# A change to a kernel

A Trainium2 kernel in Tile. Each change is traced through the code before it is run; then its result is given, and at the end why.

## The inputs

From the reference program:

~~~python
kernel_name = 'mk_flamingo_gated_d2_seqx_r4_b9a48d'
~~~

The reference program's inputs, by name, type and shape:

~~~text
x: float32 [16, 112, 256]
ctx_1024: float32 [16, 375, 256]
g_xattn: float32 [2]
g_ffn: float32 [2]
L0_xattn_Wq: float32 [16, 256, 16]
L0_xattn_bq: float32 [16, 16]
L0_xattn_Wk: float32 [16, 256, 16]
L0_xattn_bk: float32 [16, 16]
L0_xattn_Wv: float32 [16, 256, 16]
L0_xattn_bv: float32 [16, 16]
L0_xattn_Wo: float32 [256, 256]
L0_xattn_bo: float32 [256]
L0_ffn_router_w: float32 [256, 14]
L0_ffn_rms_w: float32 [14, 256]
L0_ffn_w1: float32 [14, 256, 512]
L0_ffn_w2: float32 [14, 512, 256]
L0_ffn_rms_w_s: float32 [2, 256]
L0_ffn_w1_s: float32 [2, 256, 512]
L0_ffn_w2_s: float32 [2, 512, 256]
L1_xattn_Wq: float32 [256, 256]
L1_xattn_bq: float32 [256]
L1_xattn_Wk: float32 [256, 256]
L1_xattn_bk: float32 [256]
L1_xattn_Wv: float32 [256, 256]
L1_xattn_bv: float32 [256]
L1_xattn_Wo: float32 [256, 256]
L1_xattn_bo: float32 [256]
L1_ffn_router_w: float32 [4, 256]
L1_ffn_rn_g: float32 [256]
L1_ffn_rn_b: float32 [256]
L1_ffn_w1: float32 [4, 256, 512]
L1_ffn_ln_g: float32 [4, 512]
L1_ffn_ln_b: float32 [4, 512]
L1_ffn_w2: float32 [4, 512, 256]
L1_ffn_on_g: float32 [256]
L1_ffn_on_b: float32 [256]
~~~

## The kernel

This version passes the check below. Parts that the changes do not touch are left out, as marked.

~~~python
from contextlib import ExitStack
import concourse.bass as bass
import concourse.tile as tile
from concourse import mybir
from concourse.masks import make_identity
from concourse._compat import with_exitstack
F32 = mybir.dt.float32
I32 = mybir.dt.int32
AF = mybir.ActivationFunctionType
ALU = mybir.AluOpType
AX = mybir.AxisListType
PSUM = bass.MemoryType.PSUM
P = 128
B, TQ, S, D = 16, 112, 375, 256
KD = D // P
N = B * TQ
NT = N // P
SC = 125
NSC = S // SC
NH, HD = 16, 16
HP = 32
NQ = 4
ER, ES = 14, 2
HID = 512
# ... lines 25 to 30 stand in the diff
TILES1 = 2 * NR + E1 - 1
WR = KD * HID + KH * D + KD
WR1 = KD * HID + KH * D + 2 * KH
EPS = 1e-5
RMS_EPS = 1.1920929e-07
COLS = {}
_n = 0
for _name, _w in (
    ("bq0", NQ), ("bk0", KD), ("bv0", KD),
    ("bq1", KD), ("bk1", KD), ("bv1", KD),
    ("rms", ES * KD), ("rn_g", KD), ("rn_b", KD),
):
    COLS[_name] = _n
    _n += _w
NCOLS = _n
NROWS = 4 * D + 4
@with_exitstack
def tile_flamingo(
    ctx: ExitStack, tc: tile.TileContext,
    x, ctxT, ctxN, wq0, wk0, wv0, wo0, wq1, wk1, wv1, wo1, cols, rows,
    router0, router1, wr, wr1, w1s, w2s, out,
):
    nc = tc.nc
    const = ctx.enter_context(tc.tile_pool(name="const", bufs=1))
    keep = ctx.enter_context(tc.tile_pool(name="keep", bufs=1))
    wpool = ctx.enter_context(tc.tile_pool(name="wpool", bufs=6))
    work = ctx.enter_context(tc.tile_pool(name="work", bufs=3))
    dense = ctx.enter_context(tc.tile_pool(name="dense", bufs=2))
# ... lines 59 to 64 left out
    x_sb = keep.tile([P, NT, D], F32, tag="x", name="x_sb")
    x_t = x.rearrange("(i p) d -> p i d", p=P)
    ctx_pool = ctx.enter_context(tc.tile_pool(name="ctxp", bufs=4))
# ... lines 68 to 82 left out
    rows_sb = dense.tile([P, KH, 4 * P], F32, tag="hT", name="rows_sb").rearrange("p m t -> p (m t)")
    nc.sync.dma_start(out=rows_sb[:, :NROWS], in_=rows.to_broadcast([P, NROWS]))
    tokens_in(nc.sync, 8, 6)
    wo0_sb = load(wo0, [P, KD, D], "wo0")
    router0_sb = load(router0, [P, KD, ER], "router0")
    router1_sb = load(router1, [P, KD, E1], "router1")
# ... lines 89 to 99 left out
    bits_i = const.tile([P, 2], I32, tag="bits_i", name="bits_i")
# ... lines 101 to 117 left out
    revi = const.tile([P, ER], F32, tag="revi", name="revi")
    for e in range(ER):
        nc.gpsimd.memset(revi[:, e : e + 1], float(ER - e))
# ... lines 121 to 127 left out
    marks_i = const.tile([P, 48], I32, tag="marks_i", name="marks_i")
# ... lines 129 to 131 left out
    below_e = const.tile([P, 2, ER, ER], F32, tag="below_e", name="below_e")
    for h, (value, op) in enumerate(((float(P), ALU.is_gt), (1.0, ALU.is_ge))):
        nc.gpsimd.memset(below_e[:, h, :, :], value)
        nc.gpsimd.affine_select(
            out=below_e[:, h, :, :], in_=below_e[:, h, :, :], pattern=[[1, ER], [-1, ER]],
# ... lines 137 to 140 left out
    lanes_i = const.tile([P, P], I32, tag="lanes_i", name="lanes_i")
# ... lines 142 to 144 left out
    tokens_i = const.tile([P, NT], I32, tag="tokens_i", name="tokens_i")
    nc.gpsimd.iota(tokens_i, pattern=[[P, NT]], base=0, channel_multiplier=1)
    tokens = const.tile([P, NT], F32, tag="tokens", name="tokens")
    nc.vector.tensor_copy(tokens, tokens_i)
    dram = ctx.enter_context(tc.tile_pool(name="dram", bufs=1, space=bass.MemoryType.DRAM))
    xn_rows = dram.tile([N, D], F32, tag="xn_rows", name="xn_rows")
    yg = dram.tile([TILES0 * P, D], F32, tag="yg", name="yg")
    xn1_rows = dram.tile([NR * P, D], F32, tag="xn1_rows", name="xn1_rows")
    yg1 = dram.tile([TILES1 * P, D], F32, tag="yg1", name="yg1")
# ... lines 154 to 162 left out
    def stats_of(mv, i, src):
        st = work.tile([P, 6], F32, tag="bnst", name="bnst")
        nc.vector.bn_stats(st, src)
        nc.vector.bn_aggr(mv[:, i, :], st)
    def small(name, w=NT):
        return work.tile([P, w], F32, tag=name, name=name, bufs=2)
# ... lines 169 to 174 left out
    def transposed(pool, tag, mv, scale):
        xT = keep.tile([P, KD, N], F32, tag="xT", name="xT")
        for i in range(0, NT, 2):
            pt = pool.tile([P, KD, 2, P], F32, tag=tag, name="ptx")
            for j in range(2):
                xn = work.tile([P, D], F32, tag="xn1", name="xn", bufs=2)
# ... lines 181 to 190 left out
    def at_once(parts):
        while True:
            try:
                next(parts)
            except StopIteration as end:
                return end.value
    def two_largest(wk, lg, e, nt):
        sh = [P, nt, e]
        def full(name, shape=sh):
            return wk.tile(shape, F32, tag=f"{name}{e}_{nt}", name=name, bufs=1)
        ohs, tmp, left = full("ohs", [P, nt, 2, e]), full("tmp"), full("left")
        rev = revi[:, ER - e : ER].unsqueeze(1).to_broadcast(sh)
        tops = []
        for r in range(2):
            top, first = full(f"top{r}", [P, nt]), full(f"first{r}", [P, nt])
            tops.append(top)
            nc.vector.tensor_reduce(top, lg, AX.X, ALU.max)
            nc.vector.tensor_tensor(tmp, lg, bc(top, sh), ALU.is_equal)
            nc.vector.tensor_tensor(tmp, tmp, rev, ALU.mult)
            nc.vector.tensor_reduce(first, tmp, AX.X, ALU.max)
            nc.vector.tensor_tensor(ohs[:, :, r, :], tmp, bc(first, sh), ALU.is_equal)
            if r == 0:
                nc.vector.scalar_tensor_tensor(left, ohs[:, :, 0, :], -3e38, lg, ALU.mult, ALU.add)
                lg = left
                yield
        return ohs, tops
    def gates_of(wk, lg, tops, e, nt, tiny, scale, powers=False):
# ... lines 218 to 220 left out
        total = wk.tile([P, nt], F32, tag=f"gs{e}_{nt}", name="gs", bufs=1)
        g, second = both[:, :n].rearrange("p (i e) -> p i e", e=e), both[:, n:]
        nc.vector.tensor_tensor(g, lg, bc(tops[0], sh), ALU.subtract)
        nc.vector.tensor_sub(second, tops[1], tops[0])
        if powers:
            yield
# ... lines 227 to 229 left out
        yield
        nc.vector.tensor_reduce(total, g, AX.X, ALU.add)
        nc.vector.scalar_tensor_tensor(total, total, tiny, second, ALU.mult, ALU.add)
        nc.vector.tensor_scalar(total, total, 1.0, None, ALU.add)
        nc.vector.reciprocal(total, total)
        if scale is not None:
            nc.vector.tensor_scalar(total, total, scale, None, ALU.mult)
        gates = keep.tile([P, nt, 2], F32, tag=f"gates{e}_{nt}", name="gates")
        nc.vector.tensor_copy(gates[:, :, 0], total)
        nc.vector.tensor_mul(gates[:, :, 1], second, total)
        return gates
    def places(wk, pool, tag, ohs, e, n, nt=NT):
        def full(name, shape, dtype=F32):
            return wk.tile(shape, dtype, tag=f"{name}{e}", name=name, bufs=1)
        both = full("both", [P, nt + 1, e])
        nc.gpsimd.memset(both[:, nt, :], 0.0)
        nc.vector.tensor_add(both[:, :nt, :], ohs[:, :, 0, :], ohs[:, :, 1, :])
        yield
        before = pool.tile([P, nt + 1, e], F32, tag=tag, name="before")
        nc.tensor.matmul(before, below, both, start=True, stop=False)
# ... lines 250 to 252 left out
                before[:, i + 1 :, :], ones, both[:, i : i + 1, :].to_broadcast(sh),
                start=False, stop=(i == nt - 1),
            )
        yield
        own_i = full("own_i", [P, e], I32)
        nc.vector.tensor_scalar(own_i, before[:, nt, :], float(P - 1), None, ALU.add)
        nc.vector.tensor_scalar(own_i, own_i, 7, None, ALU.arith_shift_right)
        own = full("own", [P, e])
        nc.vector.tensor_copy(own, own_i)
        sh = [P, 2, e, e]
        up = full("up", sh)
        nc.vector.tensor_tensor(
            up, own.unsqueeze(1).unsqueeze(1).to_broadcast(sh), below_e[:, :, :e, :e], ALU.mult
        )
        ends = full("ends", [P, 2, e])
        nc.vector.tensor_reduce(ends, up, AX.X, ALU.add)
        past = full("past", [P, n, e])
        nc.vector.tensor_tensor(
            past, ends[:, 1:2, :].to_broadcast([P, n, e]), bc(marks[:, :n], [P, n, e]), ALU.is_le
# ... lines 272 to 280 stand in the diff
        )
        sh = [P, nt, 2, e]
        nc.vector.tensor_tensor(ohs, ohs, spot.unsqueeze(2).to_broadcast(sh), ALU.mult)
        at = full("at", [P, nt, 2])
        nc.vector.tensor_reduce(at, ohs, AX.X, ALU.add)
        at_i = keep.tile([P, nt, 2], I32, tag=f"at_i{e}", name="at_i")
        nc.vector.tensor_copy(at_i, at)
        return at_i
    def takers(wk, pool, tag, at_i, e, n, nt=NT, gates=None, room=None):
        def full(name, shape, dtype=F32):
            return wk.tile(shape, dtype, tag=f"{name}{e}", name=name, bufs=1)
        parts = []
        for name, op, by in (("lane", ALU.bitwise_and, P - 1), ("tile", ALU.arith_shift_right, 7)):
            t_i = full(f"{name}_i", [P, nt, 2], I32)
            nc.vector.tensor_scalar(t_i, at_i, by, None, op)
            t = full(name, [P, nt, 2])
            nc.vector.tensor_copy(t, t_i)
            parts.append(t)
        lane, tile_ = parts
        yield
        kinds = 1 if gates is None else 2
        if room is None:
            number = full("number", [P, nt, 2, kinds * n])
            heres = [full(f"here{j}", [P, 4, 2, P]) for j in range(2)]
# ... lines 305 to 319 left out
        if gates is not None:
            nc.gpsimd.tensor_tensor(number[:, :, :, n:], own, bc(gates, sh), ALU.mult)
        yield
# ... lines 323 to 325 left out
        yield
        pn = pool.tile([P, kinds * n], F32, tag=tag, name="pn")
        def matched(i):
            w = min(4, nt - i)
            here = heres[i // 4 % 2][:, :w]
            sh = [P, w, 2, P]
            nc.vector.tensor_tensor(
                here, lanes.unsqueeze(1).unsqueeze(1).to_broadcast(sh),
                bc(lane[:, i : i + w, :], sh), ALU.is_equal,
            )
            return here
        def summed(i, here):
            for j in range(min(4, nt - i)):
                for r in range(2):
                    nc.tensor.matmul(
                        pn, here[:, j, r, :], number[:, i + j, r, :],
                        start=(i + j == 0 and r == 0), stop=(i + j == nt - 1 and r == 1),
                    )
        here = matched(0)
        for i in range(0, nt, 4):
            yield
            after = matched(i + 4) if i + 4 < nt else None
# ... lines 348 to 354 stand in the diff
        of_rows = full("of_rows", [P, n])
        nc.vector.tensor_copy(of_rows, pn[:, n:])
        return taker, of_rows
    def mv_tile(name):
        return work.tile([P, NT, 2], F32, tag="mv", name=name, bufs=2)
    def add_bias_rows(j):
        for i in range(NT):
            nc.gpsimd.tensor_add(x_sb[:, i, :], x_sb[:, i, :], rowsg[:, j, :])
    def out_proj(pool, tag, i, oT, wo_sb, g, mv):
        po = pool.tile([P, D], F32, tag=tag, name="po")
        for k in range(KD):
            nc.tensor.matmul(
                po, oT[:, k, i * P : (i + 1) * P], wo_sb[:, k, :],
                start=(k == 0), stop=(k == KD - 1),
            )
        nc.vector.scalar_tensor_tensor(
            x_sb[:, i, :], po, tg[:, g : g + 1], x_sb[:, i, :], ALU.mult, ALU.add
        )
        stats_of(mv, i, x_sb[:, i, :])
    blocks = [(t, min(4, NT - t)) for t in range(0, NT, 4)]
    mv0, mv1 = mv_tile("mv0"), mv_tile("mv1")
    def by_token(name):
        return keep.tile([P, NT], F32, tag=name, name=name)
    rstd0, rstd1, ms1, rt1, sc1 = (by_token(n) for n in ("rstd0", "rstd1", "ms1", "rt1", "sc1"))
    lg0 = keep.tile([P, NT, ER], F32, tag="lg0", name="lg0")
    def shared_weights(e):
        w = wpool.tile([P, WR1], F32, tag="w", name="w_sb")
        a = w[:, : KD * HID].rearrange("p (k h) -> p k h", k=KD)
        nc.sync.dma_start(out=a, in_=w1s[e].rearrange("(k p) h -> p k h", p=P))
        c = w[:, KD * HID : KD * HID + KH * D].rearrange("p (k d) -> p k d", k=KH)
# ... lines 385 to 389 left out
    def hidden_rows():
        return dense.tile([P, KH, 4 * P], F32, tag="hT", name="hT")
    def hidden_piece(new_bank, hT, e, t0, n, m):
# ... lines 393 to 399 left out
        nc.scalar.activation(hT[:, m, : n * P], ph, AF.Silu)
    def output_piece(new_bank, hT, e, t0, j):
        c, i = both[e][1], t0 + j
        py = new_bank()[:, :D]
        for m in range(KH):
            nc.tensor.matmul(
                py, hT[:, m, j * P : (j + 1) * P], c[:, m, :],
                start=(m == 0), stop=(m == KH - 1),
            )
        nc.vector.scalar_tensor_tensor(
            x_sb[:, i, :], py, tg[:, 2:3], x_sb[:, i, :], ALU.mult, ALU.add
        )
    with tc.tile_pool(name="a0", bufs=2) as a0, tc.tile_pool(
        name="a0_s", bufs=1, space=PSUM
    ) as ps_s, tc.tile_pool(name="a0_t", bufs=1, space=PSUM) as ps_t:
        oT = keep.tile([P, KD, N], F32, tag="oT", name="oT0")
        xT = keep.tile([P, KD, N], F32, tag="xT", name="xT")
# ... lines 417 to 427 left out
        def single(j):
            return ps_t.tile([P, 512], F32, tag=f"t{j}", name=f"pt{j}")
# ... lines 430 to 480 left out
        def normed0(i):
            xns[i] = work.tile([P, 2, D], F32, tag="xnp", name="xnp", bufs=2)
# ... lines 483 to 595 left out
        def normed1(i):
            xns[i] = work.tile([P, D], F32, tag="xn1", name="xn1", bufs=2)
# ... lines 598 to 603 left out
            pt = bank()[:, :D].rearrange("p (k t) -> p k t", k=KD)
            for k in range(KD):
                nc.tensor.transpose(pt[:, k, :], xn[:, k * P : (k + 1) * P], ident)
            nc.scalar.copy(xT[:, :, i * P : (i + 1) * P], pt)
        def logits(i):
            pr = bank()[:, :ER]
            for k in range(KD):
                nc.tensor.matmul(
                    pr, xT[:, k, i * P : (i + 1) * P], router0_sb[:, k, :],
                    start=(k == 0), stop=(k == KD - 1),
                )
            nc.scalar.activation(lg0[:, i, :], pr, AF.Identity, scale=rt1[:, i : i + 1])
        quads = [(b, c) for b in range(B) for c in range(NQ)]
        last = len(quads)
        side = {}
        def at(step, where, f, *args):
            side.setdefault((step, where), []).append((f, args))
        hT = hidden_rows()
        pieces = [(hidden_piece, (bank, hT, 0, *blocks[0], m)) for m in range(KH)]
# ... lines 623 to 629 stand in the diff
        at(10, 3, shared_weights, 1)
        for i in (0, 2):
            at(4 + i // 2, 3, biased, i)
        for i, n in ((4, 2), (6, 6), (8, 14), (10, 18), (12, 22)):
            at(n, 3, measured, i)
            at(n + 2, 3, normed0, i)
            at(n + 3, 1, turned, i)
            at(n + 3, 3, biased, i)
        at(0, 1, queries, 0, 1)
        at(0, 2, values, 0, 0)
        for b in range(B):
            n0 = b * NQ
            if b + 2 < B:
                at(n0, 0, context, b + 2)
            at(n0, 0, keys, b, 1)
            at(n0, 2, values, b, 1)
            at(n0 + 1, 0, values, b, 2)
            if b + 1 < B:
                at(n0 + 2, 0, keys, b + 1, 0)
# ... lines 649 to 653 left out
        for i in range(NT):
# ... lines 655 to 677 left out
        place.update(at=1)
        turned(0)
        turned(2)
        place.update(at=0)
        queries(0, 0)
        pTs = {}
        def beside(n, where):
            place.update(at=where, n=0)
            for f, args in side.get((n, where), ()):
                f(*args)
        for n in range(max(side)[0] + 1):
            place["pair"] = {}
            if n < last:
                scores(n)
            beside(n, 0)
            if n - 2 in pTs:
                apply(n - 2, pTs.pop(n - 2))
            beside(n, 1)
            beside(n, 2)
            if n < last:
                maxima(n)
            if 0 < n <= last:
                pTs[n - 1] = turned_scores(n - 1)
            beside(n, 3)
# ... lines 702 to 726 stand in the diff
                nc.vector.tensor_scalar(
                    xgT[:, k, :], px[:, k, :], w[:, WR - KD + k : WR - KD + k + 1], None, ALU.mult
                )
            return w, xgT
        def routed_hidden(w, xgT):
            a = w[:, : KD * HID].rearrange("p (k h) -> p k h", k=KD)
            ph = ps_h.tile([P, KH, P], F32, tag="h", name="phr")
            for m in range(KH):
                for k in range(KD):
                    nc.tensor.matmul(
# ... lines 737 to 743 stand in the diff
            c = w[:, KD * HID : KD * HID + KH * D].rearrange("p (k d) -> p k d", k=KH)
# ... lines 745 to 753 stand in the diff
            return ps_y.tile([P, D], F32, tag="y", name="py")
        def run(units, after=lambda n: None):
            prev = None
            for n, (e, t0, w) in enumerate([*units, (None, None, None)]):
                if e is not None:
                    hT = hidden_rows()
                    for m in range(KH):
                        hidden_piece(h_bank, hT, e, t0, w, m)
                if prev is not None:
                    for j in range(prev[3]):
                        output_piece(y_bank, *prev[:3], j)
                if e is not None:
                    after(n)
                prev = (hT, e, t0, w)
        units = [(e, t0, w) for t0, w in blocks for e in range(ES)]
        first, rest = [units[2], units[1], units[3]], units[4:]
        found = {}
        def route(n):
            if n == 0:
# ... lines 773 to 798 stand in the diff
    written.enter_context(tc.manual_schedule())
    with tc.tile_pool(name="a1", bufs=2) as a1, tc.tile_pool(
        name="a1_mm", bufs=3, space=PSUM
    ) as ps_mm, tc.tile_pool(name="a1_s", bufs=2, space=PSUM) as ps_s, tc.tile_pool(
        name="a1_t", bufs=1, space=PSUM
    ) as ps_t, tc.tile_pool(name="a1_o", bufs=2, space=PSUM) as ps_o:
        xs = keep.tile([P, KD, N], F32, tag="oT", name="xT1")
        rows_c = {}
        def context_rows(b):
            rows_c[b] = a1.tile([SC, NSC, D], F32, tag="ctxn", name="ctxn_sb", bufs=4)
            nc.sync.dma_start(out=rows_c[b], in_=ctxN[:, b])
        def product(name, left, right):
            t = pre.tile([P, KD, D], F32, tag=name, name=name)
            for c in range(KD):
                pw = ps_mm.tile([P, D], F32, tag="mm", name="pw")
                for k in range(KD):
                    nc.tensor.matmul(
                        pw, left[:, k, c * P : (c + 1) * P], right[:, k, :],
                        start=(k == 0), stop=(k == KD - 1),
# ... lines 818 to 838 left out
        def y_bank():
            return ps_o.tile([P, 512], F32, tag="av", name="py")
        ys = {}
        def fetch(i):
            for r in range(2):
                y = a1.tile([P, D], F32, tag="yb", name="yb", bufs=8)
                nc.gpsimd.indirect_dma_start(
                    out=y, out_offset=None, in_=yg,
                    in_offset=bass.IndirectOffsetOnAxis(ap=at_i[:, i, r : r + 1], axis=0),
                )
                ys[i, r] = y
        def combine(i):
            for r in range(2):
                nc.vector.scalar_tensor_tensor(
                    x_sb[:, i, :], ys.pop((i, r)), gates[:, i, r : r + 1], x_sb[:, i, :],
# ... lines 854 to 858 left out
        def normed2(i):
            xns[i] = work.tile([P, D], F32, tag="xn1", name="xn2", bufs=2)
# ... lines 861 to 875 left out
        def hidden(u):
            hTs[u] = hidden_rows()
            for m in range(KH):
                yield hidden_piece, (h_bank, hTs[u], *rest[u], m)
        def output(u):
            for j in range(rest[u][2]):
                yield output_piece, (y_bank, hTs[u], *rest[u][:2], j)
        def tick(c):
            if c + 3 < NT:
                fetch(c + 3)
            if c < NT:
                combine(c)
            if 0 <= c - 1 < NT:
                normed2(c - 1)
            if 0 <= c - 2 < NT:
# ... lines 891 to 918 left out
        oT = keep.tile([P, KD, N], F32, tag="xT", name="oT1")
# ... lines 920 to 966 left out
        def turn1(p):
            pp = ps_t.tile([SC, NSC, TQ], F32, tag="t", name="ppT")
# ... lines 969 to 995 left out
        rg = pre.tile([P, KD, E1], F32, tag="rg", name="rg")
# ... lines 997 to 1000 left out
        pb = ps_mm.tile([P, E1], F32, tag="mm", name="pb")
# ... lines 1002 to 1005 left out
        rbias = pre.tile([P, E1], F32, tag="rbias", name="rbias")
        nc.vector.tensor_copy(rbias, pb)
        lg1 = keep.tile([P, NT, E1], F32, tag="lg1", name="lg1")
        rstd3, inv3 = by_token("rstd3"), by_token("inv3")
        f1 = several.enter_context(tc.tile_pool(name="f1", bufs=2))
# ... lines 1011 to 1013 left out
        dense_tiles = [*range(R0), *range(R0 + NR, NT)]
        own_x, acc = {}, {}
        for i, (w, half, k) in zip(dense_tiles, spare):
            own_x[i] = w[:, :, half]
            acc[i] = (wv0_sb if w is wk0_sb else wo0_sb)[:, k, :]
# ... lines 1019 to 1024 left out
        def normed3(i):
            xns[i] = work.tile([P, D], F32, tag="xn1", name="xn3", bufs=2)
# ... lines 1027 to 1030 left out
            if i not in own_x:
                r = i - R0
                nc.sync.dma_start(out=xn1_rows[r * P : (r + 1) * P, :], in_=xns[i])
            nc.gpsimd.tensor_add(x_sb[:, i, :], x_sb[:, i, :], rowsg[:, 3, :])
        def turned3(i):
# ... lines 1036 to 1041 left out
            else:
                xrs[i] = f1.tile([P, KD, P], F32, tag="xr", name="xr")
            nc.scalar.copy(xrs[i], pt)
        def logits3(i):
            pr = ps_mm.tile([P, E1], F32, tag="mm", name="pr1")
# ... lines 1047 to 1053 left out
        late = {}
        def at(step, where, f, *args):
            late.setdefault((step, where), []).append((f, args))
        def beside(step, where):
            for f, args in late.get((step, where), ()):
                f(*args)
        for i in range(NT):
            n = -(-(i + 1) * P // TQ) + 1
            at(n, 1, project1, i)
            at(n, 1, measured3, i)
            at(n + 1, 0, normed3, i)
            at(n + 1, 1, turned3, i)
            at(n + 2, 0, logits3, i)
        mv4 = mv_tile("mv4")
        units = [(e, i) for e in range(E1) for i in dense_tiles[:R0]]
        ahead = len(units)
        units += [(None, t) for t in range(TILES1)]
        units += [(e, i) for i in dense_tiles[R0:] for e in range(E1)]
        weights, loads = {}, []
# ... lines 1073 to 1086 stand in the diff
            else:
                nc.sync.dma_start(out=w, in_=wr1[e])
        rows_in, xgs, hs, zs, h1s, asked = {}, {}, {}, {}, {}, set()
        def rows_tile(name):
            return a1.tile([P, NSC, D], F32, tag="ctxn", name=name, bufs=4)[:, 0, :]
        room = {name: hidden_rows() for name in ("z", "h")}
        def turn_of(name, u):
            return room[name][:, units.index(u) % KH, :]
        def rows_for(u):
            if u[0] is None and u not in asked:
                asked.add(u)
                g = ctx_pool.tile([P, KD, S], F32, tag="ctx", name="xg1_sb")[:, 0, :D]
# ... lines 1099 to 1105 stand in the diff
        def unit_in(u):
            px = ps_t.tile([P, KD, P], F32, tag="t", name="px1")
            g = rows_in.pop(u)
            for k in range(KD):
                nc.tensor.transpose(px[:, k, :], g[:, k * P : (k + 1) * P], ident)
            xgs[u] = f1.tile([P, KD, P], F32, tag="xgT1", name="xgT1", bufs=3)
            nc.scalar.copy(xgs[u], px)
        def unit_hidden(u):
            w, x_u = weights[key_of(u)], xgs.pop(u) if u[0] is None else xrs[u[1]]
            ph = ps_mm.tile([P, HID], F32, tag="mm", name="ph1")
            for k in range(KD):
                nc.tensor.matmul(
                    ph, x_u[:, k, :], w[:, k * HID : (k + 1) * HID],
                    start=(k == 0), stop=(k == KD - 1),
                )
            mvh = f1.tile([P, 1, 2], F32, tag="mvh", name="mvh", bufs=4)
            stats_of(mvh, 0, ph)
            r = f1.tile([P, 2], F32, tag="rh", name="rh", bufs=4)
            nc.scalar.activation(r[:, 0:1], mvh[:, 0, 1:2], AF.Sqrt, bias=eps)
            hs[u] = ph, mvh, r
        def unit_normed(u):
# ... lines 1127 to 1129 left out
            if u[0] is None:
# ... lines 1131 to 1139 left out
        def unit_turn(u):
            w, z = weights[key_of(u)], zs.pop(u)
            pt = ps_o.tile([P, KH, P], F32, tag="av", name="ptz")
            for m in range(KH):
                nc.tensor.transpose(pt[:, m, :], z[:, m * P : (m + 1) * P], ident)
            hT = turn_of("h", u).rearrange("p (m t) -> p m t", m=KH)
            c = KD * HID + KH * D
            for m in range(KH):
                nc.scalar.activation(
                    hT[:, m, :], pt[:, m, :], AF.Relu,
                    bias=w[:, c + KH + m : c + KH + m + 1], scale=w[:, c + m : c + m + 1],
                )
            h1s[u] = hT
        def unit_out(u):
            (e, i), w, hT = u, weights[key_of(u)], h1s.pop(u)
            py = ps_s.tile([P, D], F32, tag="s", name="py1")
            for m in range(KH):
                c = KD * HID + m * D
                nc.tensor.matmul(
                    py, hT[:, m, :], w[:, c : c + D], start=(m == 0), stop=(m == KH - 1)
# ... lines 1160 to 1166 stand in the diff
            if e == 0:
                nc.scalar.mul(own, py, gate)
            else:
                nc.vector.scalar_tensor_tensor(own, py, gate, own, ALU.mult, ALU.add)
            if e == E1 - 1:
                to_end.append((i, own))
        gates_d = {}
        def dense_gates(i0, powers=False):
            sh = [P, R0, E1]
            lg = lg1[:, i0 : i0 + R0, :]
            ohs, tops = yield from two_largest(f1, lg, E1, R0)
            tops = yield from gates_of(f1, lg, tops, E1, R0, 1e-8, None, powers)
            g = f1.tile(sh, F32, tag="gates_d", name="gates_d")
            more = f1.tile(sh, F32, tag="more_d", name="more_d", bufs=1)
            nc.vector.tensor_tensor(g, ohs[:, :, 0, :], bc(tops[:, :, 0], sh), ALU.mult)
            nc.vector.tensor_tensor(more, ohs[:, :, 1, :], bc(tops[:, :, 1], sh), ALU.mult)
            nc.vector.tensor_add(g, g, more)
            for j in range(R0):
                gates_d[i0 + j] = g[:, j, :]
        def routing():
            lg = lg1[:, R0 : R0 + NR, :]
            ohs, tops = yield from two_largest(f1, lg, E1, NR)
            parts = places(f1, ps_t, "t", ohs, E1, TILES1, NR)
            next(parts)
            yield
            gating = gates_of(f1, lg, tops, E1, NR, 1e-8, None)
# ... lines 1193 to 1205 stand in the diff
            )
        to_end, ending = [], []
        def end_first():
            i, y = to_end.pop(0)
            if (i, 1) in ys:
                nc.vector.tensor_add(y, y, ys.pop((i, 1)))
            stats_of(mv4, i, y)
            r = f1.tile([P, 1], F32, tag="rf", name="rf", bufs=4)
            nc.scalar.activation(r, mv4[:, i, 1:2], AF.Sqrt, bias=eps)
            ending.append((i, y, r))
        def end_last():
            i, y, r = ending.pop(0)
            nc.vector.reciprocal(r, r)
            nc.vector.scalar_tensor_tensor(
                y, y, mv4[:, i, 0:1], rowsg[:, 2, :], ALU.subtract, ALU.mult
            )
            nc.vector.scalar_tensor_tensor(y, y, r, x_sb[:, i, :], ALU.mult, ALU.add)
            nc.sync.dma_start(out=out[i * P : (i + 1) * P, :], in_=y)
        def end_one():
            if to_end:
                end_first()
            if len(ending) > 1 or ending and not to_end:
                end_last()
        def fetch1(i, r):
            added = r == 1 and i % 2 == 1
            if not added:
                ys[i, r] = a1.tile([P, D], F32, tag="yb", name="yb1", bufs=8)
# ... lines 1233 to 1239 stand in the diff
        for c in range(13, NT + 2):
            tick(c)
            if c - 13 < KD:
                queries1(0, c - 13)
        ps, pTs = {}, {}
        def attend(n):
            if n < B:
                ps[n] = scores1(n)
            if n + 2 < B:
                context(n + 2)
                context_rows(n + 2)
            if n == B - 2:
                for key in loads:
                    weights_in(key)
            if 0 <= n - 2 < B:
                apply1(n - 2, pTs.pop(n - 2))
            if n % G in (1, 2) and (n // G + 1) * G < B:
                queries1((n // G + 1) * G, n % G - 1)
        def attended(n):
# ... lines 1259 to 1262 left out
        at(R0 + 6, 1, at_once, dense_gates(0))
        for n in range(B):
            attend(n)
            beside(n, 0)
            attended(n)
            beside(n, 1)
        parts, gating = routing(), dense_gates(R0 + NR, True)
        counts = {1: (0, 2), 2: (1, 1), 3: (1, 2), 4: (1, 1), 5: (1, 1), 6: (2, 0)}
        stored = ahead + TILES1 + 1
        fetches = [(R0, 0), (R0 + 1, 0)]
        for i in range(R0, R0 + NR):
            if i + 2 < R0 + NR:
                fetches.append((i + 2, 0))
            fetches.append((i, 1))
        steps = len(units) + 2
        def go_on(k):
            for _ in range(k):
                next(parts, None)
        for j in range(steps):
            n = B + j
            attend(n)
# ... lines 1284 to 1296 stand in the diff
                unit_normed(units[j])
            if j >= ahead - 1:
                first = j + 2 if j >= ahead else j + 1
                for u in units[first : j + 3]:
                    if u[0] is None:
                        unit_in(u)
            if 0 <= j - 2:
                unit_out(units[j - 2])
            attended(n)
            beside(n, 1)
            go_on(counts.get(j, (0, 0))[1])
            if ahead + 4 <= j < stored:
                if j - ahead in (4, 5, 9, 12):
                    next(gating, None)
                elif j % 3 == 0:
                    end_one()
            if j >= stored:
                for i, r in [fetches.pop(0) for _ in range(min(5 if j == stored else 4, len(fetches)))]:
# ... lines 1315 to 1323 left out
_ARGS = [
    "x", "ctxT", "ctxN", "wq0", "wk0", "wv0", "wo0", "wq1", "wk1", "wv1", "wo1", "cols", "rows",
    "router0", "router1", "wr", "wr1", "w1s", "w2s",
]
def kernel(**inputs):
    import numpy as np
    import concourse.bacc as bacc
    from concourse.bass_utils import run_bass_kernel_spmd
# ... lines 1332 to 1349 left out
    cols = np.concatenate(
# ... lines 1351 to 1361 left out
        axis=1,
    )
    rows = np.concatenate(
# ... lines 1365 to 1369 left out
    laid = {
# ... lines 1371 to 1382 left out
        "rows": rows,
        "router0": split(a["L0_ffn_router_w"]),
        "router1": split(a["L1_ffn_router_w"].T),
        "wr": np.concatenate(
            [rows_of(a["L0_ffn_w1"]), rows_of(a["L0_ffn_w2"]), rows_of(a["L0_ffn_rms_w"][..., None])],
            axis=2,
# ... lines 1389 to 1391 left out
        "wr1": np.concatenate(
            [rows_of(a["L1_ffn_w1"]), rows_of(a["L1_ffn_w2"])]
            + [a[n].reshape(E1, KH, P).transpose(0, 2, 1) for n in ("L1_ffn_ln_g", "L1_ffn_ln_b")],
            axis=2,
# ... lines 1396 to 1412 left out
~~~

## The check

Each version is built for the chip and then run in the instruction-level simulator with its race detector on. The run must end, and the outputs must be finite and agree with the reference within bounds. A version can fail by a data race, a semaphore race, a deadlock, NaN or inf, wrong values, a read of memory that it has not written, or a refusal by the build. The simulator fills memory that was never written with NaN and refuses most reads of bytes that still belong to an earlier tile. Tile gives a tile its slot at its first write; tiles of one tag take their slots in the order in which the code first writes them, while other ready work may be reordered; a deadlock over slots is found when the kernel is built. The race detector takes semaphore waits and drains, with what follows from them, as order. Queue order serves between TensorE's matmuls and transposes, except in the row-tile case below; on another engine it does not order a compute instruction's write after an earlier compute instruction's read, whatever the distance. It also counts as data races, when nothing orders them, two engines on one PSUM bank and 32-partition quadrant, reads included; two matmuls from different row tiles of one tiling mode into one bank and quadrant; and two Pool instructions in which different Q7 cores both read or both write the same 16 partitions, the cores being counted from each operand's start partition. A wait on an engine's compute instruction covers its earlier compute instructions. Most reads of SBUF or PSUM bytes last written under another tensor's name are refused, padding included.

## Change 1, to the kernel above

~~~diff
--- before.py
+++ after.py
@@ -25,6 +25,7 @@
 KH = HID // P
 E1 = 4
 TILES0 = 2 * NT + ER - 1
+OFTEN0 = TILES0 - 5
 ND = 4
 NR = NT - ND
 R0 = ND // 2
@@ -272,9 +273,11 @@
         )
         owner = full("owner", [P, n])
         nc.vector.tensor_reduce(owner, past, AX.X, ALU.add)
-        owner_i = full("owner_i", [P, n], I32)
+        owner_i = keep.tile([P, n], I32, tag=f"owner_i{e}", name="owner_i")
         nc.vector.tensor_scalar(owner_i, owner, float(e - 1), None, ALU.min)
-        yield owner_i
+        total_i = keep.tile([P, 1], I32, tag=f"total_i{e}", name="total_i")
+        nc.vector.tensor_copy(total_i, ends[:, 1, e - 1 : e])
+        yield owner_i, total_i
         spot = full("spot", [P, nt, e])
         nc.vector.tensor_tensor(
             spot, before[:, :nt, :], ends[:, 0:1, :].to_broadcast([P, nt, e]), ALU.add
@@ -348,7 +351,7 @@
             summed(i, here)
             here = after
         yield
-        taker = full("taker", [P, n], I32)
+        taker = keep.tile([P, n], I32, tag=f"taker{e}", name="taker")
         nc.vector.tensor_copy(taker, pn[:, :n])
         if gates is None:
             return taker
@@ -623,7 +626,13 @@
         pieces += [(output_piece, (bank, hT, 0, blocks[0][0], j)) for j in range(blocks[0][1])]
         for n, (f, args) in enumerate(pieces):
             at(last + 1 + n, 2, f, *args)
+        def blank():
+            z = work.tile([P, D], F32, tag="xn1", name="zero", bufs=2)
+            nc.gpsimd.memset(z, 0.0)
+            for t in range(OFTEN0, TILES0):
+                nc.sync.dma_start(out=yg[t * P : (t + 1) * P, :], in_=z)
         at(1, 1, gate_tanh)
+        at(9, 3, blank)
         for j in range(4):
             at(2 + j // 2, 3, gated, j)
         at(8, 3, shared_weights, 0)
@@ -702,25 +711,20 @@
     written.close()
     mv2 = mv_tile("mv2")
     pre = ctx.enter_context(tc.tile_pool(name="pre", bufs=1))
-    with tc.tile_pool(name="f0", bufs=3) as f0, tc.tile_pool(
-        name="f0_h", bufs=3, space=PSUM
-    ) as ps_h, tc.tile_pool(name="f0_y", bufs=3, space=PSUM) as ps_y, tc.tile_pool(
-        name="f0_x", bufs=2, space=PSUM
-    ) as ps_x:
-        ohs, tops = at_once(two_largest(f0, lg0, ER, NT))
+    def routed(first, end, wp, sb, ps_h, ps_y, ps_x):
         def routed_in(t):
-            w = wpool.tile([P, WR1], F32, tag="w", name="wr_sb")[:, :WR]
+            w = wp.tile([P, WR1], F32, tag="w", name="wr_sb")[:, :WR]
             e = nc.values_load(
                 owner_i[0:1, t : t + 1], engines=[mybir.EngineType.SP], min_val=0, max_val=ER - 1
             )
             nc.sync.dma_start(out=w, in_=wr[bass.ds(e, 1)].rearrange("o p w -> p (o w)"))
-            g = f0.tile([P, D], F32, tag="xg", name="xg_sb", bufs=4)
+            g = sb.tile([P, D], F32, tag="xg", name="xg_sb", bufs=4)
             nc.gpsimd.indirect_dma_start(
                 out=g, out_offset=None, in_=xn_rows,
                 in_offset=bass.IndirectOffsetOnAxis(ap=taker[:, t : t + 1], axis=0),
             )
             px = ps_x.tile([P, KD, P], F32, tag="x", name="px")
-            xgT = f0.tile([P, KD, P], F32, tag="xgT", name="xgT")
+            xgT = sb.tile([P, KD, P], F32, tag="xgT", name="xgT")
             for k in range(KD):
                 nc.tensor.transpose(px[:, k, :], g[:, k * P : (k + 1) * P], ident)
             for k in range(KD):
@@ -737,7 +741,7 @@
                         ph[:, m, :], a[:, k, m * P : (m + 1) * P], xgT[:, k, :],
                         start=(k == 0), stop=(k == KD - 1),
                     )
-            hT = f0.tile([P, KH, P], F32, tag="hTr", name="hTr")
+            hT = sb.tile([P, KH, P], F32, tag="hTr", name="hTr")
             nc.scalar.activation(hT, ph, AF.Silu)
             return hT
         def routed_out(t, w, hT):
@@ -745,9 +749,25 @@
             py = ps_y.tile([P, D], F32, tag="y", name="pyr")
             for m in range(KH):
                 nc.tensor.matmul(py, hT[:, m, :], c[:, m, :], start=(m == 0), stop=(m == KH - 1))
-            y = f0.tile([P, D], F32, tag="yr", name="yr")
+            y = sb.tile([P, D], F32, tag="yr", name="yr")
             nc.vector.tensor_copy(y, py)
             nc.sync.dma_start(out=yg[t * P : (t + 1) * P, :], in_=y)
+        ready, prev = routed_in(first), None
+        for t in range(first, end):
+            w, xgT = ready
+            if t + 1 < end:
+                ready = routed_in(t + 1)
+            hT = routed_hidden(w, xgT)
+            if prev is not None:
+                routed_out(*prev)
+            prev = (t, w, hT)
+        routed_out(*prev)
+    with tc.tile_pool(name="f0", bufs=3) as f0, tc.tile_pool(
+        name="f0_h", bufs=3, space=PSUM
+    ) as ps_h, tc.tile_pool(name="f0_y", bufs=3, space=PSUM) as ps_y, tc.tile_pool(
+        name="f0_x", bufs=2, space=PSUM
+    ) as ps_x:
+        ohs, tops = at_once(two_largest(f0, lg0, ER, NT))
         def h_bank():
             return ps_h.tile([P, 512], F32, tag="h", name="ph")
         def y_bank():
@@ -773,26 +793,24 @@
                 parts = places(f0, ps_x, "x", ohs, ER, TILES0)
                 next(parts)
                 next(parts)
-                found["owner"] = next(parts)
+                found["owner"], found["total"] = next(parts)
                 found["at"] = at_once(parts)
             if n == 1:
                 found["taker"] = at_once(
                     takers(f0, ps_x, "x", found["at"], ER, TILES0)
                 )
         run(first, route)
-        at_i, owner_i, taker = (found[name] for name in ("at", "owner", "taker"))
+        at_i, owner_i, taker, total_i = (found[name] for name in ("at", "owner", "taker", "total"))
         gates = at_once(gates_of(f0, lg0, tops, ER, NT, 1e-9, tg[:, 2:3]))
-        ready = routed_in(0)
-        prev = None
-        for t in range(TILES0):
-            w, xgT = ready
-            if t + 1 < TILES0:
-                ready = routed_in(t + 1)
-            hT = routed_hidden(w, xgT)
-            if prev is not None:
-                routed_out(*prev)
-            prev = (t, w, hT)
-        routed_out(*prev)
+        routed(0, OFTEN0, wpool, f0, ps_h, ps_y, ps_x)
+    total = nc.values_load(total_i[0:1, 0:1], min_val=0, max_val=TILES0)
+    with tc.If(total > OFTEN0):
+        with tc.tile_pool(name="g0w", bufs=2) as g0w, tc.tile_pool(name="g0", bufs=2) as g0, tc.tile_pool(
+            name="g0_h", bufs=2, space=PSUM
+        ) as g0_h, tc.tile_pool(name="g0_y", bufs=2, space=PSUM) as g0_y, tc.tile_pool(
+            name="g0_x", bufs=2, space=PSUM
+        ) as g0_x:
+            routed(OFTEN0, TILES0, g0w, g0, g0_h, g0_y, g0_x)
     rstd2 = by_token("rstd2")
     mv3 = mv_tile("mv3")
     written = ExitStack()
@@ -1073,14 +1091,14 @@
         def key_of(u):
             return ("t", u[1]) if u[0] is None else (units.index(u) < ahead, u[0])
         loads = [key_of(units[0]), key_of(units[R0])]
-        routed = {}
+        sorted_ = {}
         def weights_in(key):
             w = wpool.tile([P, WR1], F32, tag="w", name="wr1_sb")
             weights[key] = w
             kind, e = key
             if kind == "t":
                 e = nc.values_load(
-                    routed["owner"][0:1, e : e + 1], engines=[mybir.EngineType.SP],
+                    sorted_["owner"][0:1, e : e + 1], engines=[mybir.EngineType.SP],
                     min_val=0, max_val=E1 - 1,
                 )
                 nc.sync.dma_start(out=w, in_=wr1[bass.ds(e, 1)].rearrange("o p w -> p (o w)"))
@@ -1099,7 +1117,7 @@
                 nc.gpsimd.indirect_dma_start(
                     out=g, out_offset=None, in_=xn1_rows,
                     in_offset=bass.IndirectOffsetOnAxis(
-                        ap=routed["taker"][:, u[1] : u[1] + 1], axis=0
+                        ap=sorted_["taker"][:, u[1] : u[1] + 1], axis=0
                     ),
                 )
                 rows_in[u] = g
@@ -1160,7 +1178,7 @@
                 )
             if e is None:
                 y = rows_tile("yr1")
-                nc.vector.tensor_scalar(y, py, routed["rows"][:, i : i + 1], None, ALU.mult)
+                nc.vector.tensor_scalar(y, py, sorted_["rows"][:, i : i + 1], None, ALU.mult)
                 nc.sync.dma_start(out=yg1[i * P : (i + 1) * P, :], in_=y)
                 return
             own, gate = acc[i], gates_d[i][:, e : e + 1]
@@ -1193,13 +1211,13 @@
             next(gating)
             next(parts)
             yield
-            routed["owner"] = next(parts)
+            sorted_["owner"] = next(parts)[0]
             yield
-            routed["at"] = at_once(parts)
+            sorted_["at"] = at_once(parts)
             yield
             gates = at_once(gating)
-            routed["taker"], routed["rows"] = yield from takers(
-                f1, ps_t, "t", routed["at"], E1, TILES1, NR, gates,
+            sorted_["taker"], sorted_["rows"] = yield from takers(
+                f1, ps_t, "t", sorted_["at"], E1, TILES1, NR, gates,
                 lambda: keep.tile([P, KD, N], F32, tag="oT", name="tables").rearrange(
                     "p k n -> p (k n)"
                 ),
@@ -1233,7 +1251,7 @@
             nc.gpsimd.indirect_dma_start(
                 out=ys[i, 0 if added else r], out_offset=None, in_=yg1,
                 in_offset=bass.IndirectOffsetOnAxis(
-                    ap=routed["at"][:, i - R0, r : r + 1], axis=0
+                    ap=sorted_["at"][:, i - R0, r : r + 1], axis=0
                 ),
                 compute_op=ALU.add if added else ALU.bypass,
             )
@@ -1284,13 +1302,13 @@
             if j < len(units):
                 unit_hidden(units[j])
             for u in units[j + 1 : j + 4]:
-                if key_of(u) not in weights and (u[0] is not None or "owner" in routed):
+                if key_of(u) not in weights and (u[0] is not None or "owner" in sorted_):
                     weights_in(key_of(u))
             beside(n, 0)
             if 0 <= j - 1 < len(units):
                 unit_turn(units[j - 1])
             go_on(counts.get(j, (0, 0))[0])
-            if "taker" in routed:
+            if "taker" in sorted_:
                 for u in units[j + 1 : j + 6]:
                     rows_for(u)
             if j < len(units):
~~~

### Trace

1. The diff in order.
   - `OFTEN0 = TILES0 - 5`: with NT=14 and ER=14, TILES0=41 and OFTEN0=36.
   - `places`: `owner_i` moves to `keep` (tag `owner_i{e}`), `total_i` [P,1] is new there, and the yield becomes a pair.
   - `takers`: `taker` moves to `keep` (tag `taker{e}`).
   - `blank`, at step (9,3): one `work` tile of tag "xn1" (2 slots) and five stores to `yg` rows 4608..5247.
   - Routed code becomes `routed(first, end, ...)` with pools as parameters. The first call covers 0..35 with `wpool` and the f0 pools.
   - `total = nc.values_load(...)`, then `tc.If(total > OFTEN0)` with new SBUF pools g0w and g0 and PSUM pools g0_h, g0_y and g0_x, covering 36..40.
   - The layer-1 dict `routed` becomes `sorted_`, and `next(parts)[0]` takes the owner.

2. Meaning of `total_i`. `below_e` half 0 holds 128 under `is_gt`, and half 1 holds 1 under `is_ge`. `own` is (count+127)>>7, the tiles per expert. `ends[:, 1, e-1]` is therefore the inclusive sum over all experts, the number of tiles in use. The maximum is within 41, as `max_val=TILES0` states. The source [P,1] fp32 matches the [P,1] int32 output, and the values are small whole numbers. Every partition holds the same number because `ones` sums across partitions, so reading partition 0 is sound.

3. Boundary of the condition. With total=36, tiles 0..35 are in use and the first call computes exactly those; 36>36 is false. With total=37, tile 36 is needed and 37>36 is true. With total=41, tiles 36..40 are all computed. No off-by-one.

4. Can `fetch` read an unwritten row of `yg`? Its index `at_i` is a position inside an owner's tile, below total*128. If the branch is skipped, total is at most 36 and every index is below 4608. Rows above that also hold zeros from `blank`. Inside a taken branch, tiles past total use an owner clamped by `min(e-1)` to 13 and a taker of 0, which is a valid row of `xn_rows`. Finite values land in rows nobody asks for.

5. Generators. `places` yields after `both`, after the matmuls, then the pair. `route` does two `next` calls and unpacks the third. Layer 1 consumes the same sequence and takes `[0]`. `at_once` ignores the remaining yields and returns `at_i`. The layer-1 `total_i4` is written and never read, which harms nothing.

6. Names. `routed` is now a function, and each printed dictionary use is `sorted_`. The parameter `first` shadows the list only inside the function. `owner_i` and `taker` are assigned before the first call. `total` in `gates_of` is local to it.

7. Lifetimes. The branch runs after `f0` closes. It reads `owner_i`, `taker`, `xn_rows` and `ident`. The first two now sit in `keep` with tags of their own for e=14 and e=4, so layer 1 does not take their slots. `total_i14` is in `keep` as well. Nothing in the branch reads an f0 tile.

8. `blank` and tag "xn1". The `memset` fills all of z, [P,256], before the five stores read it, and z's last reader is traced in the same call. This phase follows written order, so could z's slot await a later instruction? A token tile 0 needs batches 0 and 1, that is quads 0..7 plus the two-step lag, so `normed1(0)` belongs after about step 9. At most one other live tile is plausible against 2 slots. The exact `normed1` steps are on left-out lines.

9. Order on `yg`. Zero stores and the branch's stores hit the same DRAM rows. The Trainium skill's DMA page says two DMAs on one queue are not ordered and that the completion semaphore is the order. Both go through the tracked tile `yg`, so a write-after-write dependency gives that wait, and `fetch` reads the tracked `yg` after both.

10. Slots of g0w: 2 buffers, but how many w tiles are live? At t=37, `ready = routed_in(38)` is traced while `prev` is (36, w36, hT36) and w37 is current. That is three w tiles for two slots. Does w38 wait on something behind itself? The load of w38 waits for w36's release, which needs the matmuls of `routed_out(36)`. Those need hT36, w36 and a py slot, none of which depends on w38.

11. Following step 10 per engine. PE has the transposes of g38 first; they need a px slot: px36 was released by xgT36's writes. Then `routed_hidden(37)` and `routed_out(36)` are free of w38. VectorE has `tensor_scalar` for xgT38 traced ahead of the `tensor_copy` of y36. The matmuls that free w36 do not need that copy: g0_y has 2 slots and this is py36, the first of them. At t=38, w39 waits for `routed_out(37)`, which needs a fresh py slot (the second). At t=39, `routed_out(38)` needs py36 freed by the copy of y36.

12. In strict written order that copy sits behind xgT38, which needs w38, which needs only w36's matmuls. But PE matters: of tile 38's work `routed_out(36)` follows the transposes only, and these need no w. On SP, the load of w38 precedes the store of y36, and y36's slot is needed only by y38. Last trip: t=40 loads nothing, then `routed_out(39)` and `routed_out(40)` finish. No cycle forms even in written order: each waited-for matmul depends on older loads only. The cost is lost overlap.

13. Other g0 rings. xg has 4 slots. xgT38 needs xgT36 freed by `routed_hidden(36)`, already traced. hTr: hT38 needs hT36 freed by `routed_out(36)`, traced at t=37. ph: one bank each, freed by the Silu activation. All close.

14. Space. PSUM in the branch: h 2048 B is one bank, y and x one bank each after padding, so 2+2+2=6 of 8, with the f0 banks returned. SBUF: g0w 2*8224=16448 B, and g0 4096+2048+4096+2048=12288 B, 28736 B together. f0 held 16 KiB for xg, xgT, hTr and yr, 8 KiB of `here` tiles, 4592 B of `number`, 2296 of `past` and more, over 31 KiB, all released. `keep` grows by about 0.3 to 0.6 KiB outside f0. The total of the other phases cannot be formed from the printed lines.

15. Operands in the branch. The body is the same as in f0: GpSimd touches no PSUM, DMA touches SBUF and DRAM only, VectorE and ScalarE read PSUM with SBUF outputs. `values_load` without `engines` gives every engine the value for the branch. The second `manual_schedule` opens after the branch, so the branch is not inside a manual region.

16. Weighing. The riskiest access is the conditional store to `yg` and its later read by `fetch`, closed by `total > OFTEN0` matching the in-use tile count and by the tracked tile. The two-slot weight ring closes by step 12. What remains open is how the conditional block joins the surrounding waits, the small `keep` growth and the hidden `normed1` steps. No printed line leads to a failure, so the forecast is that the version passes.

Verdict before the run: it passes the check (chance of passing: 70 in 100).

### Result

The version passed the check. It also gave the right result on a Trainium2 chip.

## Why change 1 passed

A near version deadlocked:

~~~text
DeadlockException: Deadlock detected!
Tile wr_sb_6218 (needed by I-6217, BassTileConditionalBlock from kernel.py::801) is waiting for a slot of tag 'w' of pool 'wpool' (bufs=6); only 2 of that tag's slots are held (by w_sb_753, w_sb_883), but this control-flow block can't start until as many are free as its body uses.
If the tiles on a line above must be live at the same time, raise bufs= for their tag or give some of them another tag.
  line 1416, in kernel: with tile.TileContext(nc) as tc:
~~~

From that version to this one (the hunks that bear on the fault; 13 others are left out):

~~~diff
--- before.py
+++ after.py
@@ -706,17 +712,12 @@
     mv2 = mv_tile("mv2")
     pre = ctx.enter_context(tc.tile_pool(name="pre", bufs=1))
-    with tc.tile_pool(name="f0", bufs=3) as f0, tc.tile_pool(
-        name="f0_h", bufs=3, space=PSUM
-    ) as ps_h, tc.tile_pool(name="f0_y", bufs=3, space=PSUM) as ps_y, tc.tile_pool(
-        name="f0_x", bufs=2, space=PSUM
-    ) as ps_x:
-        ohs, tops = at_once(two_largest(f0, lg0, ER, NT))
+    def routed(first, end, wp, sb, ps_h, ps_y, ps_x):
         def routed_in(t):
-            w = wpool.tile([P, WR1], F32, tag="w", name="wr_sb")[:, :WR]
+            w = wp.tile([P, WR1], F32, tag="w", name="wr_sb")[:, :WR]
             e = nc.values_load(
                 owner_i[0:1, t : t + 1], engines=[mybir.EngineType.SP], min_val=0, max_val=ER - 1
             )
             nc.sync.dma_start(out=w, in_=wr[bass.ds(e, 1)].rearrange("o p w -> p (o w)"))
-            g = f0.tile([P, D], F32, tag="xg", name="xg_sb", bufs=4)
+            g = sb.tile([P, D], F32, tag="xg", name="xg_sb", bufs=4)
             nc.gpsimd.indirect_dma_start(
                 out=g, out_offset=None, in_=xn_rows,
@@ -749,7 +750,23 @@
             for m in range(KH):
                 nc.tensor.matmul(py, hT[:, m, :], c[:, m, :], start=(m == 0), stop=(m == KH - 1))
-            y = f0.tile([P, D], F32, tag="yr", name="yr")
+            y = sb.tile([P, D], F32, tag="yr", name="yr")
             nc.vector.tensor_copy(y, py)
             nc.sync.dma_start(out=yg[t * P : (t + 1) * P, :], in_=y)
+        ready, prev = routed_in(first), None
+        for t in range(first, end):
+            w, xgT = ready
+            if t + 1 < end:
+                ready = routed_in(t + 1)
+            hT = routed_hidden(w, xgT)
+            if prev is not None:
+                routed_out(*prev)
+            prev = (t, w, hT)
+        routed_out(*prev)
+    with tc.tile_pool(name="f0", bufs=3) as f0, tc.tile_pool(
+        name="f0_h", bufs=3, space=PSUM
+    ) as ps_h, tc.tile_pool(name="f0_y", bufs=3, space=PSUM) as ps_y, tc.tile_pool(
+        name="f0_x", bufs=2, space=PSUM
+    ) as ps_x:
+        ohs, tops = at_once(two_largest(f0, lg0, ER, NT))
         def h_bank():
             return ps_h.tile([P, 512], F32, tag="h", name="ph")
@@ -786,19 +803,13 @@
         at_i, owner_i, taker, total_i = (found[name] for name in ("at", "owner", "taker", "total"))
         gates = at_once(gates_of(f0, lg0, tops, ER, NT, 1e-9, tg[:, 2:3]))
-        def routed(first, end):
-            ready, prev = routed_in(first), None
-            for t in range(first, end):
-                w, xgT = ready
-                if t + 1 < end:
-                    ready = routed_in(t + 1)
-                hT = routed_hidden(w, xgT)
-                if prev is not None:
-                    routed_out(*prev)
-                prev = (t, w, hT)
-            routed_out(*prev)
-        routed(0, OFTEN0)
-        total = nc.values_load(total_i[0:1, 0:1], min_val=0, max_val=TILES0)
-        with tc.If(total > OFTEN0):
-            routed(OFTEN0, TILES0)
+        routed(0, OFTEN0, wpool, f0, ps_h, ps_y, ps_x)
+    total = nc.values_load(total_i[0:1, 0:1], min_val=0, max_val=TILES0)
+    with tc.If(total > OFTEN0):
+        with tc.tile_pool(name="g0w", bufs=2) as g0w, tc.tile_pool(name="g0", bufs=2) as g0, tc.tile_pool(
+            name="g0_h", bufs=2, space=PSUM
+        ) as g0_h, tc.tile_pool(name="g0_y", bufs=2, space=PSUM) as g0_y, tc.tile_pool(
+            name="g0_x", bufs=2, space=PSUM
+        ) as g0_x:
+            routed(OFTEN0, TILES0, g0w, g0, g0_h, g0_y, g0_x)
     rstd2 = by_token("rstd2")
     mv3 = mv_tile("mv3")
~~~

The riskiest place is the weight ring of the conditional block. In the near version, `routed(OFTEN0, TILES0)` ran under `tc.If` and took its weights from `wpool.tile([P, WR1], F32, tag="w", name="wr_sb")`, whose tag has six slots.

The message supplies the deciding rule: the block cannot start until as many slots are free as its body uses. Two slots stay held by `w_sb_753` and `w_sb_883`, likely the two `shared_weights` tiles. The units in `rest = units[4:]` read those only after the block, through `hidden` and `output`. That leaves 6 - 2 = 4 free, while the body traces tiles 36 to 40, five weight tiles. Five is the likely count, because the message prints none.

The passing version keeps `wpool` for tiles 0 to 35. Inside the `If` it opens `tc.tile_pool(name="g0w", bufs=2)` and passes `g0w` as `wp`. No tile outside the block holds a slot of that pool. Its two slots recycle among the five tiles: `w38` waits only for the matmuls of `routed_out` on tile 36, and those need nothing of `w38`.

`g0` and the three PSUM pools are also opened inside, but the message does not say they were needed. The near version stopped at the build, so nothing of it reached a chip.

The trace in hindsight. The forecast was right. Steps 10 to 12 carry the deadlock question: the two-slot ring inside the block has no cycle, and the pass agrees. Steps 3, 4 and 9 close the skipped and repeated rows of `yg`. 

The trace never asked why the block needs its own weight pool, so it missed the slots that the shared weights hold in `wpool` across the block. Step 16 left exactly this open as "how the conditional block joins the surrounding waits". The result settles that doubt for this version, along with the `keep` growth and the `normed1` steps of step 8, which rested on left-out lines.

To carry over. When tiles move into a `tc.If` body, list for each pool tag the slots held by tiles that are read again only after the block, and where there are any, compare what remains with the tiles the body takes. A ring that recycles well in straight code can still keep the block from starting.
